# A change to a kernel

A Trainium2 kernel in Tile. Each change is traced through the code before it is run; then its result is given, and at the end why.

## The inputs

From the reference program:

~~~python
kernel_name = 'mk_macaron_d1_jaxref_r4_f21ebb'
_drawn_inputs = setup_inputs
def setup_inputs(seed: int=0):
    np.random.seed(seed)
    _w = jnp.asarray
    def _L0_attn_setup():
        import math
        import jax, jax.numpy as jnp
        import numpy as np
        K_TOP = 8
        D_HEAD = 32
        def causal_topk_adjacency(x, K):
            B, T, D = x.shape
            sim = jnp.einsum('btd,bsd->bts', x, x) / math.sqrt(D)
            causal = jnp.tril(jnp.ones((T, T), dtype=bool), k=-1)
            neg = jnp.finfo(sim.dtype).min
            sim_m = jnp.where(causal[None], sim, neg)
            vals, idx = jax.lax.top_k(sim_m, K)
            valid = (vals > neg).astype(x.dtype)
            b = jnp.arange(B)[:, None, None]
            t = jnp.arange(T)[None, :, None]
            A = jnp.zeros((B, T, T), x.dtype).at[b, t, idx].max(valid)
            return A
        key = jax.random.key(seed)
        ks = jax.random.split(key, 3)
        B, T, D = (2, 1024, 256)
        x = jax.random.normal(ks[0], (B, T, D), dtype=jnp.float32)
        W_q = jax.random.normal(ks[1], (D_HEAD, D), dtype=jnp.float32) * (1.0 / math.sqrt(D))
        W_k = jax.random.normal(ks[2], (D_HEAD, D), dtype=jnp.float32) * (1.0 / math.sqrt(D))
        gain = jnp.ones((D,), dtype=jnp.float32)
        bias = jnp.zeros((D,), dtype=jnp.float32)
        log_mix = jnp.zeros((), dtype=jnp.float32)
        log_scale = jnp.zeros((), dtype=jnp.float32)
        return {'x': x, 'W_q': W_q, 'W_k': W_k, 'gain': gain, 'bias': bias, 'log_mix': log_mix, 'log_scale': log_scale}
    _L0_attn_in = _L0_attn_setup()
    def _L0_ffn_setup():
        import jax, jax.numpy as jnp
        import numpy as np
        DIM = 256
        N_EXPERTS = 8
        D_FF = 512
        TOP_K = 2
        key = jax.random.key(seed)
        ks = jax.random.split(key, 5)
        s = 0.02
        return {'x': jax.random.normal(ks[0], (2, 512, DIM), dtype=jnp.float32), 'gate_w': jax.random.normal(ks[1], (N_EXPERTS, DIM), dtype=jnp.float32) * s, 'w1': jax.random.normal(ks[2], (N_EXPERTS, D_FF, DIM), dtype=jnp.float32) * s, 'w2': jax.random.normal(ks[3], (N_EXPERTS, DIM, D_FF), dtype=jnp.float32) * s, 'w3': jax.random.normal(ks[4], (N_EXPERTS, D_FF, DIM), dtype=jnp.float32) * s}
    _L0_ffn_in = _L0_ffn_setup()
    _d = {'L0_attn_x': _L0_attn_in['x'], 'L0_attn_W_q': _L0_attn_in['W_q'], 'L0_attn_W_k': _L0_attn_in['W_k'], 'L0_attn_gain': _L0_attn_in['gain'], 'L0_attn_bias': _L0_attn_in['bias'], 'L0_attn_log_mix': _L0_attn_in['log_mix'], 'L0_attn_log_scale': _L0_attn_in['log_scale'], 'L0_ffn_gate_w': _L0_ffn_in['gate_w'], 'L0_ffn_w1': _L0_ffn_in['w1'], 'L0_ffn_w2': _L0_ffn_in['w2'], 'L0_ffn_w3': _L0_ffn_in['w3']}
    _x0 = _d['L0_attn_x']
    _d['L0_attn_x'] = jax.random.normal(jax.random.fold_in(jax.random.key(seed), 1), (8, 512, 256), dtype=_x0.dtype)
    del _x0
    return _d
def setup_inputs(seed=0):
    import zlib
    import numpy as np
    out = dict(_drawn_inputs(seed))
    spreads = {'L0_attn_gain': (1.0, 0.2), 'L0_attn_bias': (0.0, 0.1)}
    factors = {'L0_ffn_gate_w': 3.228, 'L0_ffn_w1': 2.873, 'L0_ffn_w2': 2.877, 'L0_ffn_w3': 2.881}
    for name, (base, spread) in spreads.items():
        noise = np.random.default_rng([zlib.crc32(name.encode()), seed]).standard_normal(out[name].shape)
        drawn = base * np.exp(spread * noise) if base else spread * noise
        out[name] = jnp.asarray(drawn.astype(out[name].dtype))
    for name, factor in factors.items():
        out[name] = (out[name] * factor).astype(out[name].dtype)
    return out
~~~

## The kernel

This version passes the check below. Parts that the changes do not touch are left out, as marked.

~~~python
import math
from contextlib import ExitStack, nullcontext
import concourse.bass as bass
import concourse.tile as tile
from concourse import mybir
from concourse.masks import make_identity
from concourse._compat import with_exitstack
F32 = mybir.dt.float32
I32 = mybir.dt.int32
U32 = mybir.dt.uint32
AF = mybir.ActivationFunctionType
ALU = mybir.AluOpType
AX = mybir.AxisListType
PSUM = bass.MemoryType.PSUM
DRAM = bass.MemoryType.DRAM
P = 128
SLOTS = 256
PAD = SLOTS
EPS = 1e-5
NEG = -3.4028234663852886e38
HIT = 3.0e38
MASKED = -1.0e9
# ... lines 23 to 37 left out
):
    nc = tc.nc
    B, T, D = x.shape
    DH = wqT.shape[1]
    E = gwT.shape[1]
    KD = D // P
    FF = wexp.shape[1] // (3 * KD)
    KF = FF // P
    NC = T // P
    NJ = B * NC
    N = B * T
    NH = SLOTS // P
    def most_tiles(m):
        return (2 * m + E * (SLOTS - 1)) // SLOTS
    def least_full(m):
        return max((2 * m - E * (SLOTS - 1) + SLOTS - 1) // SLOTS, 0)
    NT = most_tiles(N)
    NG = NT * NH
    const = ctx.enter_context(tc.tile_pool(name="const", bufs=1))
    dram = ctx.enter_context(tc.tile_pool(name="dram", bufs=1, space=DRAM))
    wpool = ctx.enter_context(tc.tile_pool(name="wpool", bufs=3))
    work = ctx.enter_context(tc.tile_pool(name="work", bufs=2))
    small = ctx.enter_context(tc.tile_pool(name="small", bufs=4))
    route_pool = ctx.enter_context(tc.tile_pool(name="route", bufs=1))
    ps_h = ctx.enter_context(tc.tile_pool(name="ps_h", bufs=3, space=PSUM))
    ps_x = ctx.enter_context(tc.tile_pool(name="ps_x", bufs=1, space=PSUM))
    ps_y = ctx.enter_context(tc.tile_pool(name="ps_y", bufs=1, space=PSUM))
    ps_a = ctx.enter_context(tc.tile_pool(name="ps_a", bufs=3, space=PSUM))
    ident = const.tile([P, P], F32, tag="ident", name="ident")
    make_identity(nc, ident)
    ones = const.tile([P, P], F32, tag="ones", name="ones")
    nc.vector.memset(ones, 1.0)
    zeros = const.tile([P, D], F32, tag="zeros", name="zeros")
    nc.vector.memset(zeros, 0.0)
    before = const.tile([P, P], F32, tag="before", name="before")
# ... lines 73 to 75 left out
    def iota(name, shape, pattern, base=0, channel_multiplier=0):
        t = const.tile(shape, F32, tag=name, name=name)
        nc.gpsimd.iota(
            t, pattern=pattern, base=base, channel_multiplier=channel_multiplier, allow_small_or_imprecise_dtypes=True
        )
        return t
# ... lines 82 to 90 left out
    HALF = B // 2 * NC
    keep = const.tile([P, E, HALF], F32, tag="keep", name="keep")
    nc.vector.memset(keep, 1.0)
    nc.vector.memset(keep[:, :, 0:1], 0.0)
    gw_sb = const.tile([P, KD, E], F32, tag="gw_sb", name="gw_sb")
    nc.scalar.dma_start(gw_sb, gwT.rearrange("(k p) e -> p k e", p=P))
    gmean = const.tile([P, E], F32, tag="gmean", name="gmean")
    pgm = ps_a.tile([P, E], F32, tag="pa", name="pgm")
# ... lines 99 to 101 left out
    gwc = const.tile([P, KD, E], F32, tag="gwc", name="gwc")
    nc.vector.tensor_sub(gwc, gw_sb, gmean.unsqueeze(1).to_broadcast([P, KD, E]))
    wkq_sb = const.tile([P, KD, P // DH, DH], F32, tag="wkq_sb", name="wkq_sb")
    gain_sb = const.tile([P, D], F32, tag="gain_sb", name="gain_sb")
    bias_sb = const.tile([P, D], F32, tag="bias_sb", name="bias_sb")
    mix_in = const.tile([P, 1], F32, tag="mix_in", name="mix_in")
    scale_in = const.tile([P, 1], F32, tag="scale_in", name="scale_in")
    mix = const.tile([P, 1], F32, tag="mix", name="mix")
    rest = const.tile([P, 1], F32, tag="rest", name="rest")
    mix_gain = const.tile([P, D], F32, tag="mix_gain", name="mix_gain")
    scale = const.tile([P, 1], F32, tag="scale", name="scale")
    def load_parameters():
        for n in range(P // DH):
            nc.sync.dma_start(wkq_sb[:, :, n, :], (wqT if n % 2 else wkT).rearrange("(k p) h -> p k h", p=P))
        nc.sync.dma_start(gain_sb, gain.to_broadcast([P, D]))
        nc.sync.dma_start(bias_sb, bias.to_broadcast([P, D]))
        nc.sync.dma_start(mix_in, log_mix.to_broadcast([P, 1]))
        nc.sync.dma_start(scale_in, log_scale.to_broadcast([P, 1]))
    def derive_parameters():
        nc.scalar.activation(mix, mix_in, AF.Sigmoid)
        nc.vector.tensor_scalar(rest, mix, -1.0, 1.0, ALU.mult, ALU.add)
        nc.vector.tensor_scalar(mix_gain, gain_sb, mix, None, ALU.mult)
        sp_abs = const.tile([P, 1], F32, tag="sp_abs", name="sp_abs")
        nc.vector.scalar_tensor_tensor(sp_abs, scale_in, -1.0, scale_in, ALU.mult, ALU.min)
        sp_exp = const.tile([P, 1], F32, tag="sp_exp", name="sp_exp")
        nc.scalar.activation(sp_exp, sp_abs, AF.Exp)
        sp_log = const.tile([P, 1], F32, tag="sp_log", name="sp_log")
        nc.scalar.activation(sp_log, sp_exp, AF.Ln, bias=1.0)
        nc.vector.scalar_tensor_tensor(scale, scale_in, 0.0, sp_log, ALU.max, ALU.add)
        nc.vector.tensor_scalar(scale, scale, 0.01, None, ALU.add)
    first = []
    for i in range(2):
        t = const.tile([P, 2 * P], F32, tag=f"first{i}", name=f"first{i}")
        nc.vector.memset(t[:, P:], -MASKED)
        first.append(t)
    later = const.tile([P, P], F32, tag="later", name="later")
# ... lines 138 to 141 left out
    for i in range(2):
        t = const.tile([P, T], F32, tag=f"queries{i}", name=f"queries{i}")
        nc.vector.memset(t, 0.0)
        queries.append(t)
    def moments(mv, src, chunks, name):
        stats = small.tile([P, NC, 6], F32, tag="stats", name=f"stats_{name}_{chunks[0]}")
        for c in chunks:
            nc.vector.bn_stats(stats[:, c, :], src[:, c, :])
            nc.vector.bn_aggr(mv[:, c, :], stats[:, c, :])
    def inverse_root(y, var, name):
        n = var.shape[-1]
        v = small.tile([P, n], F32, tag="ln_v", name=f"v_{name}")
        nc.vector.tensor_scalar(v, var, EPS, None, ALU.add)
        half = small.tile([P, n], I32, tag="ln_half", name=f"half_{name}")
        nc.vector.tensor_scalar(half, v.bitcast(I32), 1, None, ALU.logical_shift_right)
        guess = small.tile([P, n], I32, tag="ln_guess", name=f"guess_{name}")
        nc.vector.tensor_scalar(guess, half, -1.0, float(0x5F3759DF), ALU.mult, ALU.add)
        last = guess.bitcast(F32)
        for i in range(3):
            if i == 1:
                yield
            a = small.tile([P, n], F32, tag="ln_a", name=f"a{i}_{name}")
            nc.vector.scalar_tensor_tensor(a, last, -0.5, v, ALU.mult, ALU.mult)
            nc.vector.tensor_mul(a, a, last)
            z = y if i == 2 else small.tile([P, n], F32, tag=f"ln_y{i}", name=f"y{i}_{name}")
            nc.vector.scalar_tensor_tensor(z, a, 1.5, last, ALU.add, ALU.mult)
            last = z
    def normalised(src, mv, y, name):
        xn = work.tile([P, NC, D], F32, tag="xn", name=f"xn_{name}", bufs=3)
        for c in range(NC):
            nc.vector.tensor_scalar(
                xn[:, c, :], src[:, c, :], mv[:, c, 0:1], y[:, c : c + 1], ALU.subtract, ALU.mult
            )
        return xn
    def transposed(xn, name):
        xnT = work.tile([P, KD, T], F32, tag="xnT", name=f"xnT_{name}")
        for k in range(KD):
            pt = ps_a.tile([P, 512], F32, tag="pa", name=f"pt_{name}_{k}")
            for c in range(NC):
                nc.tensor.transpose(pt[:, c * P : (c + 1) * P], xn[:, c, k * P : (k + 1) * P], ident)
            nc.scalar.copy(xnT[:, k, :], pt[:, :T])
        return xnT
    class Ffn:
        def __init__(self, name, i):
            self.name, self.row_of = name, row_of[i]
            self.base = PAD + i * N
            def state(tag, shape):
                return const.tile(shape, F32, tag=f"{tag}_{name}", name=f"{tag}_{name}")
# ... lines 190 to 198 left out
            self.tiles = state("tiles", [P, 1])
            for t in (self.count, self.offset, self.table, self.owner, self.done):
                nc.gpsimd.memset(t, 0.0)
        def gates(self, b, columns):
            pg = ps_a.tile([P, NC, E], F32, tag="pa", name=f"pg_{self.name}_{b}")
            for c in range(NC):
                for k in range(KD):
                    nc.tensor.matmul(
                        pg[:, c, :],
                        lhsT=columns[:, k, c * P : (c + 1) * P],
                        rhs=gwc[:, k, :],
                        start=(k == 0),
                        stop=(k == KD - 1),
                    )
            nc.scalar.copy(self.logits[:, :, b * NC : (b + 1) * NC], pg.rearrange("p c e -> p e c"))
    rows_d = dram.tile([PAD + 2 * N, D], F32, tag="rows_d", name="rows_d")
    def clear_rows():
        for t in (rows_d, out):
            nc.sync.dma_start(
                t[:PAD, :].rearrange("(h p) d -> p h d", p=P), zeros.unsqueeze(1).to_broadcast([P, PAD // P, D])
            )
    def seq_rows(t, ffn, b):
        return t[ffn.base + b * T : ffn.base + (b + 1) * T, :].rearrange("(c p) d -> p c d", p=P)
    def ffn_begin(b, src, ffn):
        name = f"{ffn.name}_{b}"
        nc.sync.dma_start(seq_rows(out, ffn, b), src)
        mv = small.tile([P, NC, 2], F32, tag="mv", name=f"mv_{name}")
        columns = transposed(src, name)
        moments(mv, src, range(NC // 2), name)
        yield
        ffn.gates(b, columns)
        moments(mv, src, range(NC // 2, NC), name)
        y = ffn.rstd[:, b * NC : (b + 1) * NC]
        yield
        yield from inverse_root(y, mv[:, :, 1], name)
        yield
        xn = normalised(src, mv, y, name)
        nc.sync.dma_start(seq_rows(rows_d, ffn, b), xn)
        yield
    sizes = {}
    def route(ffn, s0, S, select, times=False):
        name = f"{ffn.name}_{s0}"
        J = S * NC
        ids = most_tiles((s0 + S) * T)
        ng = ids * NH
        js = slice(s0 * NC, s0 * NC + J)
        def rt(shape, tag, dt=F32):
            n = math.prod(shape[1:])
            room = route_pool.tile([P, sizes.setdefault(tag, n)], dt, tag=tag, name=f"{tag}_{name}")
            axes = "abc"[: len(shape) - 1]
            kinds = dict(zip(axes, shape[1:]))
            return room[:, :n].rearrange(f"p ({' '.join(axes)}) -> p {' '.join(axes)}", **kinds)
        def jb(t):
            return t.unsqueeze(1).to_broadcast([P, E, J])
        def eb(t):
            return t.unsqueeze(2).to_broadcast([P, E, J])
        def over_experts(dst, src, op):
            nc.vector.tensor_reduce(dst, src.rearrange("p e j -> p j e"), AX.X, op)
        def flat(t):
            return t.rearrange("p e j -> p (e j)")
        logits = ffn.logits[:, :, js]
        picks, tops = [], []
        left = logits
        for i in range(2):
# ... lines 263 to 272 left out
            if i == 0:
                left = rt([P, E, J], "left")
                nc.vector.scalar_tensor_tensor(left, pick, NEG, logits, ALU.mult, ALU.add)
            picks.append(pick)
            tops.append(top)
# ... lines 278 to 281 left out
        yield
        if not times:
            yield
        pc = ps_a.tile([P, 2, E * J], F32, tag="pa", name=f"pc_{name}")
        for i, lhsT in enumerate((before, ones)):
            nc.tensor.matmul(pc[:, i, :], lhsT=lhsT, rhs=flat(both), start=True, stop=True)
        starts = rt([P, E, J], "starts")
        nc.vector.tensor_copy(starts, keep[:, :, :J])
# ... lines 290 to 293 left out
        upto = rt([P, E, J], "upto")
        nc.vector.tensor_tensor_scan(flat(upto), flat(starts), flat(chunk), 0.0, ALU.mult, ALU.add)
        yield
        place = rt([P, E, J], "place")
        nc.vector.tensor_sub(flat(place), flat(upto), pc[:, 1, :])
        nc.vector.tensor_add(flat(place), flat(place), pc[:, 0, :])
        yield
        rows = rt([P, S + 1, E], "rows")
# ... lines 302 to 309 left out
        tiles = rt([P, S + 1, E], "tiles")
# ... lines 311 to 314 left out
        nc.vector.tensor_sub(opens[:, 1:, :], tiles[:, 1:, :], tiles[:, :S, :])
        opened = rt([P, S + 1, E], "opened")
        nc.vector.tensor_tensor_scan(
            flat(opened), ones[:, : (S + 1) * E], flat(opens), 0.0, ALU.mult, ALU.add
# ... lines 319 to 322 left out
        def by_expert(t):
            return t.rearrange("p s e -> p e s")
# ... lines 325 to 355 left out
        wts = rt([P, 2, J], "wts")
        den = rt([P, J], "den")
        nc.vector.tensor_scalar(den, e2, 1.0, None, ALU.add)
        nc.vector.reciprocal(den, den)
        nc.vector.tensor_scalar(wts[:, 0, :], den, 0.5, None, ALU.mult)
        nc.vector.tensor_mul(wts[:, 1, :], e2, wts[:, 0, :])
        yield
        def spread(t):
            return t.unsqueeze(3).to_broadcast([P, E, S, NC])
        by_seq = place.rearrange("p e (s c) -> p e s c", c=NC)
        dest = rt([P, E, S, NC], "dest")
        nc.vector.tensor_tensor(dest, by_seq, spread(until), ALU.is_ge)
        nc.vector.tensor_mul(dest, dest, spread(diff))
        nc.vector.tensor_add(dest, dest, spread(offs[:, :, :S]))
        nc.vector.scalar_tensor_tensor(dest, dest, float(SLOTS), by_seq, ALU.mult, ALU.add)
        yield
        slot = rt([P, 2, J], "slot", I32)
# ... lines 373 to 386 left out
        nc.vector.tensor_sub(value, ffn.row_of[:, :, js], cell)
        if select.kind != "rest":
            yield
            left_i = rt([P, E], "left_i", I32)
            nc.vector.tensor_scalar(left_i, rows_i[:, S, :], SLOTS - 1, None, ALU.bitwise_and)
            some = rt([P, E], "some")
            nc.vector.tensor_scalar(some, left_i, float(P if select.kind == "last" else SLOTS - 1), None, ALU.is_lt)
            partial = rt([P, E], "partial")
            nc.vector.tensor_add(partial, offs[:, :, S], tiles[:, S, :])
            nc.vector.tensor_mul(partial, partial, some)
            nc.vector.tensor_scalar(partial, partial, -1.0, part_of, ALU.add, ALU.is_equal)
            nc.vector.tensor_reduce(ffn.part, partial, AX.X, ALU.add)
            nc.vector.tensor_tensor(ffn.full, part_of, opened[:, S, E - 1 : E], ALU.is_lt)
            nc.vector.tensor_sub(ffn.full, ffn.full, ffn.part)
        yield
        pl = ps_a.tile([P, 2, ng], F32, tag="pa", name=f"pl_{name}")
        R = 4
        def chunks(t, r):
            return t.rearrange("p i j -> p (i j)")[:, r : r + R].unsqueeze(2)
        def multiply(r, in_lane, put):
            for q in range(R):
                nc.tensor.matmul(
                    pl, lhsT=in_lane[:, q, :], rhs=put[:, q, :, :ng], start=(r + q == 0), stop=(r + q == 2 * J - 1)
                )
        choice = select.choose()
        built = []
        for r in range(0, 2 * J, R):
            if len(built) > 1:
                multiply(*built.pop(0))
            in_lane = small.tile([P, R, P], F32, tag="in_lane", name=f"in_lane_{name}_{r}", bufs=3)
            nc.vector.tensor_tensor(
                in_lane, lane_of.unsqueeze(1).to_broadcast([P, R, P]), chunks(lane, r).to_broadcast([P, R, P]),
                ALU.is_equal,
            )
            in_group = small.tile([P, R, NG], F32, tag="in_group", name=f"in_group_{name}_{r}", bufs=2)
            nc.vector.tensor_tensor(
                in_group[:, :, :ng], group_of[:, :ng].unsqueeze(1).to_broadcast([P, R, ng]),
                chunks(group, r).to_broadcast([P, R, ng]), ALU.is_equal,
            )
            if not times:
                yield
                if built:
                    multiply(*built.pop(0))
            put = small.tile([P, R, 2, NG], F32, tag="put", name=f"put_{name}_{r}", bufs=3)
            (nc.gpsimd if times else nc.vector).tensor_mul(
                put[:, :, 0, :ng], in_group[:, :, :ng], chunks(value, r).to_broadcast([P, R, ng])
            )
            if times:
                for q in range(R):
                    w = wts.rearrange("p i j -> p (i j)")[:, r + q : r + q + 1]
                    nc.scalar.activation(put[:, q, 1, :ng], in_group[:, q, :ng], AF.Copy, scale=w)
            else:
                nc.vector.tensor_mul(put[:, :, 1, :ng], in_group[:, :, :ng], chunks(wts, r).to_broadcast([P, R, ng]))
            built.append((r, in_lane, put))
            next(choice, None)
            yield
        if not times:
            yield
        while built:
            multiply(*built.pop(0))
            if built:
                yield
        yield from choice
        yield
        known = ffn.table[:, :, :ids, :]
        nc.vector.tensor_add(known, known, pl.rearrange("p n (t h) -> p n t h", h=NH))
        yield
        yield from select.give(ids)
    class Select:
        def __init__(self, ffn, s0, p0, p1, kind, others=None):
            self.ffn, self.p0, self.take, self.kind = ffn, p0, p1 - p0, kind
            self.others, self.shared = others, NT - p0 if others else 0
            self.name = f"{ffn.name}_s{s0}"
            self.tokens = self.wslot = self.wrow = self.ends = None
        def rt(self, shape, tag):
            return route_pool.tile(shape, F32, tag=f"sel_{tag}", name=f"{tag}_{self.name}")
        def choose(self):
            ffn, take, name = self.ffn, self.take, self.name
            free = self.rt([P, 2], "free")
            nc.vector.tensor_scalar(free[:, 0:1], ffn.done, -1.0, 1.0, ALU.mult, ALU.add)
            if self.kind != "rest":
                nc.vector.tensor_mul(free[:, 0:1], free[:, 0:1], ffn.full)
            nc.vector.tensor_copy(free[:, 1:2], ffn.part if self.kind == "last" else ffn.done)
            yield
            pk = ps_a.tile([P, 2, 2], F32, tag="pa", name=f"pk_{name}")
            for i, lhsT in enumerate((before, ones)):
                nc.tensor.matmul(pk[:, i, :], lhsT=lhsT, rhs=free, start=True, stop=True)
            yield
            rank = self.rt([P, 2, 2], "rank")
            nc.vector.tensor_copy(rank, pk)
            spot = self.rt([P, 2], "spot")
            if self.kind == "last":
                nc.vector.tensor_add(spot[:, 0:1], rank[:, 0, 1:2], rank[:, 1, 0:1])
                nc.vector.tensor_sub(spot[:, 0:1], spot[:, 0:1], rank[:, 0, 0:1])
                nc.vector.scalar_tensor_tensor(
                    spot[:, 0:1], spot[:, 0:1], free[:, 1:2], rank[:, 0, 0:1], ALU.mult, ALU.add
                )
                nc.vector.tensor_add(free[:, 0:1], free[:, 0:1], free[:, 1:2])
                self.ends = const.tile([P, 2], I32, tag=f"ends_{name}", name=f"ends_{name}")
# ... lines 486 to 488 left out
                )
            elif self.others:
                nc.vector.tensor_scalar(spot[:, 1:2], self.others.ffn.tiles, -float(self.p0), 0.0, ALU.add, ALU.max)
                nc.vector.tensor_add(spot[:, 0:1], rank[:, 0, 0:1], spot[:, 1:2])
            else:
                nc.vector.tensor_copy(spot[:, 0:1], rank[:, 0, 0:1])
            self.visit = self.rt([P, NT], "visit")
            nc.vector.tensor_scalar(
                self.visit[:, :take], tile_of[:, :take], spot[:, 0:1], free[:, 0:1], ALU.is_equal, ALU.mult
            )
            if self.kind == "full":
# ... lines 500 to 502 left out
            self.owners = self.rt([P, P], "owners")
            nc.vector.tensor_scalar(self.owners, ones, ffn.owner, float(P), ALU.mult, ALU.mult)
            yield
            pw = ps_a.tile([P, NT], F32, tag="pa", name=f"pw_{name}")
            nc.tensor.matmul(pw[:, :take], lhsT=self.owners, rhs=self.visit[:, :take], start=True, stop=True)
            yield
            wrow = const.tile([P, take], I32, tag=f"wrow_{name}", name=f"wrow_{name}")
            n = self.shared
            if n:
                nc.vector.tensor_add(wrow[:, :n], pw[:, :n], self.others.wrow[:, self.others.take - n :])
            nc.vector.tensor_scalar(wrow[:, n:], pw[:, n:take], part_of, None, ALU.add)
            self.wrow = wrow
        def give(self, ids):
            ffn, take, name = self.ffn, self.take, self.name
            pT = ps_a.tile([P, 2, NH, P], F32, tag="pa", name=f"pT_{name}")
# ... lines 518 to 524 left out
            po = ps_a.tile([P, 2, NH, take], F32, tag="pa", name=f"po_{name}")
# ... lines 526 to 531 left out
            tokens = const.tile([P, NH, take], I32, tag=f"tokens_{name}", name=f"tokens_{name}")
            wslot = const.tile([P, NH, take], F32, tag=f"wslot_{name}", name=f"wslot_{name}")
# ... lines 534 to 544 left out
    def gather(dst, table, index):
        nc.gpsimd.indirect_dma_start(
            out=dst,
            out_offset=None,
            in_=table,
            in_offset=bass.IndirectOffsetOnAxis(ap=index.bitcast(U32), axis=0),
        )
    class ExpertTile:
        def __init__(self, i, tokens, select, columns):
            self.name, self.i, self.routed, self.columns = f"{select.name}_{i}", i, select, columns
            self.rows_d, self.acc_d = (t[: select.ffn.base + tokens, :] for t in (rows_d, out))
            self.w = None
            self.place = lambda pool, shape, tag, name, **kw: pool.tile(shape, F32, tag=tag, name=name, **kw)
        def fetch_weights(self):
            i, w = self.i, self.place(wpool, [P, 3 * KD * FF], tag="w", name=f"w_{self.name}")
            row = nc.sync.value_load(self.routed.wrow[0:1, i : i + 1], min_val=0, max_val=(E - 1) * P)
            nc.sync.dma_start(w, wexp[bass.ds(row, P), :])
            self.w1 = w[:, : KD * FF].rearrange("p (k f) -> p k f", k=KD)
            self.w3 = w[:, KD * FF : 2 * KD * FF].rearrange("p (k f) -> p k f", k=KD)
            self.w2 = w[:, 2 * KD * FF :].rearrange("p (k d) -> p k d", k=KF)
            self.w = w
        def fetch_rows(self):
            self.rows = []
            for h, c in enumerate(self.columns):
                xr = self.place(wpool, [P, D], tag=f"xr{h}", name=f"xr{h}_{self.name}")
                gather(xr, self.rows_d, self.routed.tokens[:, c : c + 1])
                self.rows.append(xr)
        def turn(self):
            pt = self.place(ps_x, [P, KD, SLOTS], tag="px", name=f"ptx_{self.name}")
            for k in range(KD):
                for h, xr in enumerate(self.rows):
                    nc.tensor.transpose(pt[:, k, h * P : (h + 1) * P], xr[:, k * P : (k + 1) * P], ident)
            self.xT = self.place(work, [P, KD, SLOTS], tag="xT", name=f"xT_{self.name}")
            nc.vector.tensor_copy(self.xT, pt)
        def up(self, f, half=None):
            slots = slice(0, SLOTS) if half is None else slice(half * P, (half + 1) * P)
            if f == 0 and not half:
# ... lines 582 to 595 left out
        def down(self, h):
            if h == 0:
                self.py = self.place(ps_y, [P, NH, D], tag="py", name=f"py_{self.name}")
            for f in range(KF):
                nc.tensor.matmul(
                    self.py[:, h, :],
                    lhsT=self.g[:, f, h * P : (h + 1) * P],
                    rhs=self.w2[:, f, :],
                    start=(f == 0),
                    stop=(f == KF - 1),
                )
        def put(self, h):
            c = slice(self.columns[h], self.columns[h] + 1)
            y = self.place(work, [P, D], tag=f"y{h}", name=f"y{h}_{self.name}", bufs=3)
# ... lines 610 to 619 left out
    def attention(b, x1):
        mv = small.tile([P, NC, 2], F32, tag="mv", name=f"mv_at_{b}")
# ... lines 622 to 624 left out
        y = small.tile([P, NC], F32, tag="ln_y", name=f"y_at_{b}")
# ... lines 626 to 628 left out
        xn = normalised(x1, mv, y, f"at_{b}")
        own = work.tile([P, NC, D], F32, tag="own", name=f"own_{b}")
# ... lines 631 to 636 left out
        pq = ps_a.tile([P, 512], F32, tag="pa", name=f"pq_{b}")
# ... lines 638 to 642 left out
        kq = work.tile([P, T], F32, tag="kq", name=f"kq_{b}")
# ... lines 644 to 648 left out
        after = work.tile([P, D], F32, tag="after", name=f"after_{b}")
# ... lines 650 to 654 left out
        def similar(c):
            W = (c + 1) * P
            rows = slice(c * P, W)
            psim = ps_a.tile([P, 512], F32, tag="pa", name=f"psim_{b}_{c}")
# ... lines 659 to 662 left out
            sim = work.tile([P, T], F32, tag="sim", name=f"sim_{b}_{c}")
# ... lines 664 to 669 left out
        def choose(c):
            W, sim = (c + 1) * P, sims[c]
            top = small.tile([P, 8], F32, tag="top", name=f"top_{b}_{c}")
            nc.vector.max(top, sim[:, :W])
            hit = work.tile([P, T], F32, tag="hit", name=f"hit_{b}_{c}")
            nc.vector.match_replace(hit[:, :W], top, sim[:, :W], HIT)
            nc.vector.tensor_scalar(hit[:, :W], hit[:, :W], HIT, MASKED, ALU.is_lt, ALU.mult)
            if c == 0:
                nc.vector.tensor_tensor(hit[:, :P], hit[:, :P], later, ALU.min)
            hits[c] = hit
        def score(c):
            W, hit = (c + 1) * P, hits[c]
            psc = ps_a.tile([P, 512], F32, tag="pa", name=f"psc_{b}_{c}")
            nc.tensor.matmul(psc[:, :W], lhsT=q[:, c * P : W], rhs=kq[:, :W], start=True, stop=True)
            sc = first[b % 2] if c == 0 else work.tile([P, W], F32, tag=f"sc{c}", name=f"sc_{b}_{c}")
            nmax = small.tile([P, 1], F32, tag=f"nmax{c}", name=f"nmax_{b}_{c}")
            nc.vector.tensor_tensor_reduce(
                sc[:, :W], hit[:, :W], psc[:, :W], -1.0, HIT, ALU.add, ALU.min, nmax
            )
            scores[c] = sc, nmax
        def exponential(c):
            W = max(c + 1, 2) * P
            sc, nmax = scores[c]
            ex = work.tile([P, T], F32, tag="ex", name=f"ex_{b}_{c}")
            tot = small.tile([P, 1], F32, tag=f"tot{c}", name=f"tot_{b}_{c}")
            nc.scalar.activation(ex[:, :W], sc[:, :W], AF.Exp, bias=nmax, scale=-1.0, accum_out=tot)
            exs[c] = ex, tot
        def turn(c):
            W = max(c + 1, 2) * P
            if c == 0:
                ex, tot = exs[c]
                nc.vector.scalar_tensor_tensor(tot, ex[:, P : P + 1], float(T - 2 * P), tot, ALU.mult, ALU.add)
            pt = ps_a.tile([P, 512], F32, tag="pa", name=f"pte_{b}_{c}")
            for s in range(W // P):
                nc.tensor.transpose(pt[:, s * P : (s + 1) * P], exs[c][0][:, s * P : (s + 1) * P], ident)
            exT = work.tile([P, T], F32, tag="exT", name=f"exT_{b}_{c}")
            nc.vector.tensor_scalar(exT[:, :W], pt[:, :W], 0.0, None, ALU.max)
            exTs[c] = exT
        def message(c):
            W = max(c + 1, 2) * P
            pm = ps_a.tile([P, 512], F32, tag="pa", name=f"pm_{b}_{c}")
            for s in range(W // P):
                nc.tensor.matmul(
                    pm[:, :D],
                    lhsT=exTs[c][:, s * P : (s + 1) * P],
                    rhs=after if c == 0 and s == 1 else xn[:, s, :],
                    start=(s == 0),
                    stop=(s == W // P - 1),
                )
            part = small.tile([P, 1], F32, tag="part", name=f"part_{b}_{c}")
            nc.vector.reciprocal(part, exs[c][1])
            nc.vector.tensor_scalar(part, part, 0.0, rest, ALU.max, ALU.mult)
            msg = work.tile([P, D], F32, tag="msg", name=f"msg_{b}_{c}")
            nc.vector.scalar_tensor_tensor(msg, pm[:, :D], part, gain_sb, ALU.mult, ALU.mult)
            nc.vector.tensor_add(own[:, c, :], own[:, c, :], msg)
        steps = (similar, choose, score, exponential, turn, None, message)
        for j in range(NC + len(steps) - 1):
            for lag in (1, 3, 6, 4, 2, 0):
                if 0 <= j - lag < NC:
                    steps[lag](j - lag)
            yield
        finishing.append((b, finish(b, x1, own)))
    def finish(b, x1, own):
        while place != KF - 1:
            yield
        nc.scalar.activation(own, own, AF.Gelu)
        yield
        yield
        while age < 6:
            yield
        for c in range(0, NC, 2):
            part = slice(c, c + 2)
            nc.vector.scalar_tensor_tensor(x1[:, part, :], own[:, part, :], scale, x1[:, part, :], ALU.mult, ALU.add)
            yield
        yield
        yield from ffn_begin(b, x1, second)
    first_ffn, second = Ffn("f1", 0), Ffn("f2", 1)
    AHEAD = 3
    HALF_B = B // 2
    FIRST = 6
    assert FIRST <= least_full(HALF_B * T)
    begin = Select(first_ffn, 0, 0, FIRST, "full")
    others = Select(first_ffn, HALF_B, FIRST, NT, "rest")
    def first_complete(n):
        return max(most_tiles(n * T), FIRST + E)
    EARLY = NT - HALF_B - 1
    routes, later_tiles = {}, []
    s0, p0 = 0, EARLY
    for s1, p1 in ((3, EARLY + 6), (5, EARLY + 14), (7, EARLY + 20), (B, 2 * NT)):
        assert s1 == B or p1 - NT <= least_full(s1 * T)
        select = Select(second, s0, p0, p1, "last" if s1 == B else "full", None if s0 else others)
        routes[s1] = (second, s0, s1 - s0, select)
        later_tiles += [ExpertTile(i, s1 * T, select, (i, p1 - p0 + i)) for i in range(p1 - p0)]
        s0, p0 = s1, p1
    tiles = [ExpertTile(i, HALF_B * T, begin, (i, FIRST + i)) for i in range(FIRST)]
    tiles += [ExpertTile(i, N, others, (i, NT - FIRST + i)) for i in range(EARLY - FIRST)]
    tiles += later_tiles
    room = FF * 3 // T
    columns = []
    for b in range(B):
        if b % room == 0:
            w = wpool.tile([P, 3 * KD * FF], F32, tag="w", name=f"columns_{b}")
        columns.append(
            w[:, b % room * KD * T : (b % room + 1) * KD * T].rearrange("p (k t) -> p k t", k=KD)
        )
    xin, mv_x, shifts = [], [], [None] * B
    for i in range(2):
        mv_x.append(small.tile([P, HALF_B * NC, 2], F32, tag="mv_x", name=f"mv_x_{i}", bufs=2))
    ON_DVE = (0, 1, B - 2, B - 1)
    def load(b):
        tag, bufs = ("x1", 3) if HALF_B <= b < B - 1 else ("xin", 4)
        xb = work.tile([P, NC, D], F32, tag=tag, name=f"xin_{b}", bufs=bufs)
        nc.sync.dma_start(xb, x[b].rearrange("(c p) d -> p c d", p=P))
        xin.append(xb)
    def chunks_of(b):
        i = b % HALF_B * NC
        return slice(i, i + NC)
    def stats(b, chunks=range(NC)):
        mv = mv_x[b // HALF_B][:, chunks_of(b)]
        if b in ON_DVE:
            moments(mv, xin[b], chunks, f"x_{b}")
        else:
            for c in chunks:
                junk = small.tile([P, D], F32, tag="silu", name=f"junk_{b}_{c}")
                nc.scalar.activation(junk, xin[b][:, c, :], AF.Copy, scale=-1.0 / D, accum_out=mv[:, c, 0:1])
            for c in chunks:
                junk = small.tile([P, D], F32, tag="silu", name=f"squares_{b}_{c}")
                nc.scalar.activation(junk, xin[b][:, c, :], AF.Square, bias=mv[:, c, 0:1], accum_out=mv[:, c, 1:2])
    def keep_rows(b):
        nc.sync.dma_start(seq_rows(out, first_ffn, b), xin[b])
    def deviation(half):
        mv, y = mv_x[half], first_ffn.rstd[:, half * HALF_B * NC : (half + 1) * HALF_B * NC]
        on_act = [b for b in range(half * HALF_B, (half + 1) * HALF_B) if b not in ON_DVE]
        act = slice(on_act[0] % HALF_B * NC, (on_act[-1] % HALF_B + 1) * NC)
        nc.vector.tensor_scalar(mv[:, act, 1], mv[:, act, 1], 1.0 / D, None, ALU.mult)
        yield from inverse_root(y, mv[:, :, 1], f"x_{half}")
        shift = small.tile([P, HALF_B * NC], F32, tag="shift", name=f"shift_{half}", bufs=2)
        nc.vector.scalar_tensor_tensor(shift, mv[:, :, 0], -1.0, y, ALU.mult, ALU.mult)
        nc.vector.tensor_mul(shift[:, act], mv[:, act, 0], y[:, act])
        shifts[half] = shift
    def normalise(b, chunks=range(NC), on_dve=False):
        shift = shifts[b // HALF_B][:, chunks_of(b)]
        if chunks[0] == 0:
            normal[b] = work.tile([P, NC, D], F32, tag="xn", name=f"xn_f1_{b}", bufs=3)
        xn = normal[b]
        for c in chunks:
            y = first_ffn.rstd[:, b * NC + c : b * NC + c + 1]
            if on_dve:
                nc.vector.tensor_scalar(xn[:, c, :], xin[b][:, c, :], y, shift[:, c : c + 1], ALU.mult, ALU.add)
            else:
                nc.scalar.activation(xn[:, c, :], xin[b][:, c, :], AF.Identity, bias=shift[:, c : c + 1], scale=y)
        if chunks[-1] == NC - 1:
            nc.sync.dma_start(seq_rows(rows_d, first_ffn, b), xn)
    normal = {}
    def gates(b):
        first_ffn.gates(b, columns[b])
    routing = [
        route(first_ffn, 0, HALF_B, begin, times=True), route(first_ffn, HALF_B, HALF_B, others, times=True)
    ]
    def half():
        next(routing[0], None)
    def ready(half):
        for _ in deviation(half):
            pass
    def opening():
        for b in (HALF_B, HALF_B + 1):
            for c in range(NC):
                stats(b, (c,))
                stats(b + 2, (c,))
                yield
            keep_rows(b)
            keep_rows(b + 2)
        yield from deviation(1)
        yield
        for b in (HALF_B, HALF_B + 1):
            for c in range(0, NC, 2):
                normalise(b, (c, c + 1))
                normalise(b + 2, (c, c + 1), True)
                yield
    with tc.manual_schedule():
        def load_columns(b):
            nc.sync.dma_start(columns[b].rearrange("p k t -> p (k t)"), xT[b].rearrange("p k t -> p (k t)"))
        for b in range(HALF_B):
            load_columns(b)
            load(b)
        clear_rows()
        for b in range(HALF_B, B):
            load_columns(b)
            if b < B - 1:
                load(b)
        load_parameters()
        gates(0)
        gates(1)
        gates(2)
        stats(0)
        stats(1)
        gates(3)
        stats(2)
        stats(3)
        for b in range(HALF_B):
            keep_rows(b)
        for _ in range(6):
            half()
        ready(0)
        half()
        half()
        for b in range(HALF_B):
            normalise(b)
            gates(HALF_B + b)
            half()
        load(B - 1)
        while routing[0].gi_frame is not None:
            if begin.wrow is not None and tiles[0].w is None:
                tiles[0].fetch_weights()
            half()
        routing.pop(0)
        derive_parameters()
    WAIT = 2
    waiting = []
    finishing = []
    ended = 0
    at = 0
    age = 6
    def begun():
        nonlocal age
        for b in range(B):
            while not waiting or waiting[0][0] > at:
                yield
            age = 0
            yield from attention(b, waiting.pop(0)[1])
    attending = begun()
    apart = const.tile([P, 1], F32, tag="apart", name="apart")
    def finish_on():
        nonlocal ended
        if finishing:
            b, steps = finishing[0]
            next(steps, None)
            if steps.gi_frame is None:
                finishing.pop(0)
                ended = b + 1
                if ended in routes:
                    routing.append(route(*routes[ended]))
    def route_on():
        if sides <= 3:
            return
        for _ in range(2 if shifts[1] is not None and others.tokens is None else 1):
            if routing and next(routing[0], None) is None and routing[0].gi_frame is None:
                routing.pop(0)
    place = 0
    opening_on = opening()
    opened = False
    sides = 0
    def side(i):
        nonlocal place, age, opened, sides
        sides += 1
        place, age = i, age + 1
        opened = next(opening_on, True)
        route_on()
        finish_on()
        next(attending, None)
    fetched = 0
    def fetch(last):
        nonlocal fetched
        while fetched < min(last + 1, len(tiles)) and tiles[fetched].routed.tokens is not None:
            if tiles[fetched].w is None:
                tiles[fetched].fetch_weights()
            tiles[fetched].fetch_rows()
            fetched += 1
    def complete_rows(k):
        nonlocal loaded
        while loaded < B and k + 1 >= first_complete(loaded + 1) and loaded < ended + 3:
            x1 = work.tile([P, NC, D], F32, tag="x1", name=f"x1_{loaded}", bufs=3)
            load = nc.sync.dma_start(x1, seq_rows(out, first_ffn, loaded))
            tc.add_to_no_dep_group("complete rows", load.ins)
            waiting.append((max(first_complete(loaded + 1) - 1 + WAIT, k + 1), x1))
            loaded += 1
    loaded = 0
    WHOLE = EARLY + (2 * N - E * P) // SLOTS
    SOME = EARLY + 2 * N // SLOTS
    HALVES = NT + (2 * N + E * (P - 1)) // SLOTS
    with tc.manual_schedule():
        fetch(AHEAD - 1)
        tiles[0].turn()
        for at, t in enumerate(tiles[:WHOLE]):
            for f in range(KF):
                t.up(f)
                if f + 1 < KF:
                    side(f)
            while fetched <= at + 1:
                fetch(at + 1)
                if fetched <= at + 1:
# ... lines 961 to 965 left out
            t.down(1)
            add = t.put(0)
            if fetched == at + AHEAD and tiles[fetched].routed.wrow is not None and tiles[fetched].w is None:
                tiles[at + AHEAD].fetch_weights()
            nc.gpsimd.memset(apart, 0.0)
            other = t.put(1)
            tc.declare_no_dep(other.ins, add.ins, reason="other rows")
            fetch(at + AHEAD)
            complete_rows(at)
            side(KF + 1)
    assert not routing and not finishing and next(attending, None) is None and attending.gi_frame is None
    ends = [
        nc.values_load(select.ends[0:1, i : i + 1], min_val=0, max_val=2 * NT) for i in range(2)
    ]
    rooms = {}
    BACK = {"w": 3, "xr0": 3, "xr1": 3, "xT": 2, "px": 1, "g": 2, "ph": 3, "silu": 4, "py": 1, "y0": 3, "y1": 3}
    def place(pool, shape, tag, name, **kw):
        known = rooms.setdefault(tag, [])
        if len(known) < BACK[tag]:
            known.append(pool.tile(shape, F32, tag=tag, name=name, **kw))
        else:
            known.append(known[-BACK[tag]])
        return known[-1]
    for t in tiles[WHOLE:]:
        t.place = place
    for i in range(BACK["y1"]):
        place(work, [P, D], tag="y1", name=f"y1_{i}", bufs=3)
    adds = {}
    def half_tile(at, h):
        t = tiles[at]
        with tc.manual_schedule():
            if h == 0:
                fetch(at + AHEAD - 1)
            for f in range(KF):
                t.up(f, h)
            if h == 0 and at + 1 < len(tiles):
                tiles[at + 1].turn()
            t.down(h)
# ... lines 1004 to 1008 left out
    def from_here(at):
        if at == len(tiles):
            return
        with tc.If(ends[1] > at) if at >= SOME else nullcontext():
            half_tile(at, 0)
            if at < HALVES:
                with tc.If(ends[0] > at):
                    half_tile(at, 1)
            from_here(at + 1)
# ... lines 1018 to 1030 left out
):
# ... lines 1032 to 1034 left out
    def up(w):
        e, f, d = w.shape
        return np.asarray(w).transpose(0, 2, 1).reshape(e, d // P, P, f).transpose(0, 2, 1, 3).reshape(e * P, -1)
# ... lines 1038 to 1053 left out
    args = [
        nc.dram_tensor(k, a.shape, mybir.dt.from_np(a.dtype), kind="ExternalInput").ap() for k, a in arrays.items()
    ]
    args.append(nc.dram_tensor("out_0", (PAD + 2 * b * t, d), F32, kind="ExternalOutput").ap())
# ... lines 1058 to 1062 left out
~~~

## The check

Each version is built for the chip and then run in the instruction-level simulator with its race detector on. The run must end, and the outputs must be finite and agree with the reference within bounds. A version can fail by a data race, a semaphore race, a deadlock, NaN or inf, wrong values, a read of memory that it has not written, or a refusal by the build. The simulator fills memory that was never written with NaN and refuses most reads of bytes that still belong to an earlier tile. Tile gives a tile its slot at its first write; tiles of one tag take their slots in the order in which the code first writes them, while other ready work may be reordered; a deadlock over slots is found when the kernel is built.

## Change 1, to the kernel above

~~~diff
--- before.py
+++ after.py
@@ -236,7 +236,7 @@
         nc.sync.dma_start(seq_rows(rows_d, ffn, b), xn)
         yield
     sizes = {}
-    def route(ffn, s0, S, select, times=False):
+    def route(ffn, s0, S, select, times=False, share=False):
         name = f"{ffn.name}_{s0}"
         J = S * NC
         ids = most_tiles((s0 + S) * T)
@@ -431,12 +431,12 @@
             (nc.gpsimd if times else nc.vector).tensor_mul(
                 put[:, :, 0, :ng], in_group[:, :, :ng], chunks(value, r).to_broadcast([P, R, ng])
             )
-            if times:
+            if share:
                 for q in range(R):
                     w = wts.rearrange("p i j -> p (i j)")[:, r + q : r + q + 1]
                     nc.scalar.activation(put[:, q, 1, :ng], in_group[:, q, :ng], AF.Copy, scale=w)
             else:
-                nc.vector.tensor_mul(put[:, :, 1, :ng], in_group[:, :, :ng], chunks(wts, r).to_broadcast([P, R, ng]))
+                (nc.gpsimd if times else nc.vector).tensor_mul(put[:, :, 1, :ng], in_group[:, :, :ng], chunks(wts, r).to_broadcast([P, R, ng]))
             built.append((r, in_lane, put))
             next(choice, None)
             yield
@@ -775,7 +775,7 @@
     xin, mv_x, shifts = [], [], [None] * B
     for i in range(2):
         mv_x.append(small.tile([P, HALF_B * NC, 2], F32, tag="mv_x", name=f"mv_x_{i}", bufs=2))
-    ON_DVE = (0, 1, B - 2, B - 1)
+    ON_DVE = range(HALF_B)
     def load(b):
         tag, bufs = ("x1", 3) if HALF_B <= b < B - 1 else ("xin", 4)
         xb = work.tile([P, NC, D], F32, tag=tag, name=f"xin_{b}", bufs=bufs)
@@ -799,91 +799,95 @@
         nc.sync.dma_start(seq_rows(out, first_ffn, b), xin[b])
     def deviation(half):
         mv, y = mv_x[half], first_ffn.rstd[:, half * HALF_B * NC : (half + 1) * HALF_B * NC]
-        on_act = [b for b in range(half * HALF_B, (half + 1) * HALF_B) if b not in ON_DVE]
-        act = slice(on_act[0] % HALF_B * NC, (on_act[-1] % HALF_B + 1) * NC)
-        nc.vector.tensor_scalar(mv[:, act, 1], mv[:, act, 1], 1.0 / D, None, ALU.mult)
+        if half:
+            nc.vector.tensor_scalar(mv[:, :, 1], mv[:, :, 1], 1.0 / D, None, ALU.mult)
         yield from inverse_root(y, mv[:, :, 1], f"x_{half}")
         shift = small.tile([P, HALF_B * NC], F32, tag="shift", name=f"shift_{half}", bufs=2)
-        nc.vector.scalar_tensor_tensor(shift, mv[:, :, 0], -1.0, y, ALU.mult, ALU.mult)
-        nc.vector.tensor_mul(shift[:, act], mv[:, act, 0], y[:, act])
+        nc.vector.scalar_tensor_tensor(shift, mv[:, :, 0], 1.0 if half else -1.0, y, ALU.mult, ALU.mult)
         shifts[half] = shift
-    def normalise(b, chunks=range(NC), on_dve=False):
+    def normalise(b, chunks=range(NC)):
         shift = shifts[b // HALF_B][:, chunks_of(b)]
         if chunks[0] == 0:
             normal[b] = work.tile([P, NC, D], F32, tag="xn", name=f"xn_f1_{b}", bufs=3)
         xn = normal[b]
         for c in chunks:
             y = first_ffn.rstd[:, b * NC + c : b * NC + c + 1]
-            if on_dve:
-                nc.vector.tensor_scalar(xn[:, c, :], xin[b][:, c, :], y, shift[:, c : c + 1], ALU.mult, ALU.add)
-            else:
-                nc.scalar.activation(xn[:, c, :], xin[b][:, c, :], AF.Identity, bias=shift[:, c : c + 1], scale=y)
+            nc.scalar.activation(xn[:, c, :], xin[b][:, c, :], AF.Identity, bias=shift[:, c : c + 1], scale=y)
         if chunks[-1] == NC - 1:
             nc.sync.dma_start(seq_rows(rows_d, first_ffn, b), xn)
     normal = {}
     def gates(b):
         first_ffn.gates(b, columns[b])
-    routing = [
-        route(first_ffn, 0, HALF_B, begin, times=True), route(first_ffn, HALF_B, HALF_B, others, times=True)
+    halves = [
+        route(first_ffn, 0, HALF_B, begin, times=True),
+        route(first_ffn, HALF_B, HALF_B, others, times=True, share=True),
     ]
-    def half():
-        next(routing[0], None)
+    def half(i):
+        next(halves[i], None)
     def ready(half):
         for _ in deviation(half):
             pass
     def opening():
-        for b in (HALF_B, HALF_B + 1):
-            for c in range(NC):
-                stats(b, (c,))
-                stats(b + 2, (c,))
+        for b in range(HALF_B, B):
+            for c in range(0, NC, 2):
+                normalise(b, (c, c + 1))
                 yield
             keep_rows(b)
-            keep_rows(b + 2)
-        yield from deviation(1)
-        yield
-        for b in (HALF_B, HALF_B + 1):
-            for c in range(0, NC, 2):
-                normalise(b, (c, c + 1))
-                normalise(b + 2, (c, c + 1), True)
-                yield
+    steps = [
+        [(gates, 0)],
+        [(stats, 0), (gates, 1)],
+        [(stats, 1), (gates, 2)],
+        [(stats, 2), (gates, 3)],
+        [(half, 0), (stats, 3), (gates, 4)],
+        [(half, 0), (stats, 4)],
+        [(half, 0), (stats, 5)],
+        [(half, 0), (gates, 5)],
+        [(ready, 0), (half, 0)],
+        [(half, 0)],
+        [(half, 0)],
+        [(half, 0), (gates, 6)],
+        [(half, 0), (keep_rows, 0), (normalise, 0), (load, B - 1)],
+        [(half, 0), (gates, 7), (normalise, 1)],
+        [(half, 0), (normalise, 2)],
+        [(half, 0), (normalise, 3)],
+        [(half, 0), (half, 1), (stats, 6)],
+        [(half, 0), (half, 1)],
+        [(half, 0), (half, 1), (stats, 7)],
+        [(half, 0), (half, 1)],
+        [(half, 0), (half, 1)],
+        [(half, 0), (half, 1)],
+        [(half, 0), (half, 1)],
+        [(half, 0), (ready, 1), (half, 1)],
+        [(half, 0), (half, 1)],
+        [(half, 0), (half, 1)],
+        [(half, 0), (half, 1)],
+        [(half, 0), (half, 1)],
+    ]
     with tc.manual_schedule():
         def load_columns(b):
             nc.sync.dma_start(columns[b].rearrange("p k t -> p (k t)"), xT[b].rearrange("p k t -> p (k t)"))
         for b in range(HALF_B):
             load_columns(b)
-            load(b)
+            if b:
+                load(b - 1)
+        load(HALF_B - 1)
         clear_rows()
         for b in range(HALF_B, B):
             load_columns(b)
             if b < B - 1:
                 load(b)
         load_parameters()
-        gates(0)
-        gates(1)
-        gates(2)
-        stats(0)
-        stats(1)
-        gates(3)
-        stats(2)
-        stats(3)
-        for b in range(HALF_B):
+        for step in steps:
+            for f, b in step:
+                f(b)
+        for b in range(1, HALF_B):
             keep_rows(b)
-        for _ in range(6):
-            half()
-        ready(0)
-        half()
-        half()
-        for b in range(HALF_B):
-            normalise(b)
-            gates(HALF_B + b)
-            half()
-        load(B - 1)
-        while routing[0].gi_frame is not None:
+        while halves[0].gi_frame is not None:
             if begin.wrow is not None and tiles[0].w is None:
                 tiles[0].fetch_weights()
-            half()
-        routing.pop(0)
+            half(0)
         derive_parameters()
+    routing = [halves[1]]
     WAIT = 2
     waiting = []
     finishing = []
@@ -910,18 +914,13 @@
                 if ended in routes:
                     routing.append(route(*routes[ended]))
     def route_on():
-        if sides <= 3:
-            return
-        for _ in range(2 if shifts[1] is not None and others.tokens is None else 1):
-            if routing and next(routing[0], None) is None and routing[0].gi_frame is None:
-                routing.pop(0)
+        if routing and next(routing[0], None) is None and routing[0].gi_frame is None:
+            routing.pop(0)
     place = 0
     opening_on = opening()
     opened = False
-    sides = 0
     def side(i):
-        nonlocal place, age, opened, sides
-        sides += 1
+        nonlocal place, age, opened
         place, age = i, age + 1
         opened = next(opening_on, True)
         route_on()
~~~

### Trace

1. Hunks in order.
 - `route` gains `share`.
 - The second `put` column goes to ScalarE when `share` is set. Otherwise it goes to GpSimd (`times`) or VectorE.
 - `ON_DVE` becomes `range(HALF_B)`: sequences 0–3 use `bn_stats`, 4–7 use ScalarE.
 - `deviation` and `normalise` lose their mixed slices.
 - `routing` becomes `halves`, two generators interleaved through `steps`. This touches the `route_pool` tags (bufs 1), `ps_a` tag `pa` (3 slots), `xin` (4 slots), `x1` (3 slots) and `w` (3 slots).
 - `opening` now only normalises and writes rows for 4–7.
 - The load order changes, and `route_on` loses its gate.

2. Constants: B=8, T=512, NC=4, HALF_B=4, J=16, E=8. `2 * J` is 32 and R is 4, so the lane loop makes 8 trips.

3. New operand: `(nc.gpsimd if times else nc.vector).tensor_mul(put[:, :, 1, :ng], ...)`. `put`, `in_group` and `wts` are all SBUF tiles. Of memory spaces, the Trainium skill's GPSIMD page bars that engine only from PSUM, so the operands' place is legal. The same engine writes the other column of the same tile with the same shape, so the operand closes.

4. Statistics. Sequences 4–7 give `mv[...,0]` = -mean, by `AF.Copy, scale=-1.0 / D`, and `mv[...,1]` = sum of squared deviations, by Square with that bias. `deviation(1)` multiplies all of column 1 by 1/D, and `shift` is 1.0·(-mean)·y. Half 0 holds `bn_aggr` mean and variance, and its shift is -1.0·mean·y. Both signs agree with `bias=shift, scale=y`, and values close.

5. Input slots. `xin` takes 0,1,2,3 and then 7. Is xin_0 still needed when 7 is loaded? Step 13 of `steps` runs `(keep_rows, 0), (normalise, 0), (load, B - 1)`, and `(stats, 0)` came earlier. All readers of xin_0 precede the load. `(stats, 7)` is in step 19, after it. The list order is also right: loads 0, 1, 2, then `load(HALF_B - 1)`, then 4, 5, 6, then 7.

6. Columns. `room` is 3, so `w` holds columns 0–2, 3–5 and 6–7. `tiles[0].fetch_weights()` takes the fourth `w` only after `steps`, and `(gates, 7)` is step 14. Every gate precedes it. `(half, 0)` first runs in step 5, after `(gates, 3)`. `(half, 1)` first runs in step 17, after `(gates, 7)`.

7. Shared route tags are the main question: can half 1 rewrite a one-slot tag that half 0 still reads later in program order? Half 0's call n is in step n+4 and half 1's call k in step k+16, so half 1's call k falls beside half 0's call k+12, with half 0 first.
 - Let h be the unprinted yields before the loop. The printed yields in half 0 put `wts` at call 4+h, `dest` at 5+h, `slot` and `value` at 6+h, and loop trips at 8+h through 15+h.
 - If unprinted yields all precede `wts`, half 1 rewrites `wts` beside half 0's call 16+h, one call after the last `chunks(wts, r)`.
 - `value` and `lane` follow beside 18+h.
 - One unprinted yield after `wts` would still fit, because half 0 goes first in a step. Two would not. Lines 373 to 386 are left out, so this is a narrow margin that printed lines do not break.

8. The select tags. `choose` of half 1 ("rest" skips one yield) begins at its call 7+h, beside half 0's 19+h, where `give` starts. `sel_visit` is rewritten two calls later, beside 21+h. Does `give` of half 0 still read `visit` then? The body of `give` is left out. After step 28 half 0 alone runs to its end, so only half 1's calls 1–12 are exposed. No printed line shows a late read.

9. Lane tiles: half 0's last `multiply` is at call 17+h, and half 1's first `in_lane` comes beside 19+h. `in_lane`, `in_group` and `put` therefore never mix halves.

10. PSUM slots. While half 0 holds `pl`, the others are one of `pk` or `pw` and `pc` of half 1, at most three. Half 1's `pl` is first written in its third trip, beside 21+h, after half 0's `nc.vector.tensor_add(known, known, pl...)` at 18+h. No fourth open tile of `pa` appears among the printed allocations.

11. `rstd`. Who writes half 1's columns before they are read? Steps 17–23 make seven `half(1)` calls, and step 24 runs `(ready, 1)` before the eighth. The old code made six before `ready(0)`. For half 1, `sides <= 3` left sides 4–9, also six, before deviation finished. So only six early calls were exercised, and the new order asks that the seventh not read `rstd`. The likely reader, which works on `e2`, is in left-out lines 319 to 322. A seventh-call reader would consume unwritten bytes, but no printed line places it there. Half 0 gets `ready(0)` before its fifth call, which is earlier than before.

12. Later phase. `opening` needs eight sides for rows 4–7 plus one more to finish the last `keep_rows`. The first tile of `others` is tile 6, fetched no earlier than about tile 3 at three or more sides each, so its gather follows the row writes in code. `begin` scatters only into `out[: PAD + 4*T]`, apart from the rows of 4–7. The `x1` slots of 4–6 are released by `normalise` and `keep_rows` long before `complete_rows` starts at k = 13.

13. Names: `routing = [halves[1]]` is set before `route_on` runs. `sides` and `opened` have no printed use that breaks. Second-half routes queue behind `halves[1]`, so those do not interleave.

14. Weighing: every printed dependency closes. The riskiest new accesses are half 1's one-slot rewrites, closed by the twelve-call lag of `steps` on visible yields, and the `rstd` read after seven calls, which hidden lines decide. If that read is early, the failure would be unwritten memory. If the lag is short, it would be a slot deadlock at build. Neither follows from what is printed, so a pass is the likelier forecast.

Verdict before the run: it passes the check (chance of passing: 62 in 100).

### Result

The version passed the check.

## Why change 1 passed

A near version deadlocked:

~~~text
DeadlockException: Deadlock detected!
Tile xin_7_447 (needed by I-448, InstDMACopy from kernel.py::782) is waiting for a slot of tag 'xin' of pool 'work' (bufs=4); all of that tag's slots are held by xin_0_184, xin_1_187, xin_2_190, xin_3_192.
If the tiles on a line above must be live at the same time, raise bufs= for their tag or give some of them another tag.
  line 1057, in kernel: with tile.TileContext(nc) as tc:
~~~

From that version to this one:

~~~diff
--- before.py
+++ after.py
@@ -847,5 +847,5 @@
         [(half, 0)],
         [(half, 0), (gates, 6)],
-        [(half, 0), (normalise, 0), (load, B - 1)],
+        [(half, 0), (keep_rows, 0), (normalise, 0), (load, B - 1)],
         [(half, 0), (gates, 7), (normalise, 1)],
         [(half, 0), (normalise, 2)],
@@ -881,5 +881,5 @@
             for f, b in step:
                 f(b)
-        for b in range(HALF_B):
+        for b in range(1, HALF_B):
             keep_rows(b)
         while halves[0].gi_frame is not None:
~~~

The place most easily broken is the fifth allocation of tag `xin`, which has `bufs=4`. Sequences 0 to 3 fill the four slots, and `load(B - 1)` asks for a fifth. Under `tc.manual_schedule()` each engine keeps the order written, so the load, an `nc.sync` DMA, can take xin_0's slot only if every `nc.sync` access to xin_0 is written before it. The accesses to xin_0 are `(stats, 0)`, `keep_rows(0)`, an `nc.sync` DMA which copies `xin[b]` to `out`, and `normalise(0)`.

This version writes `[(half, 0), (keep_rows, 0), (normalise, 0), (load, B - 1)]`, so the slot is free by then. The later loop `for b in range(1, HALF_B)` keeps only rows 1 to 3, whose tiles nobody replaces.

The near version left `keep_rows(0)` in the loop after `steps`, behind the load. The load waited for xin_0, whose release waited for a row copy written after the load. The message names this: `xin_7_447` waits while xin_0 to xin_3 hold all four slots. The rule comes from the code's order and the message: where `tc.manual_schedule()` fixes an engine's order, that engine's last access to a tile must be written before its first write of the tile that needs its slot. Tile found the cycle while building, so that version gives no program for a chip.

The trace in hindsight. The forecast was right, and step 5 decided it: it lists `(keep_rows, 0), (normalise, 0), (load, B - 1)` and closes with all readers of xin_0 ahead of the load. That is the dependency the near version broke, though step 14 ranked other accesses as riskier.

The counts of step 10 hold: `built` is popped when `len(built) > 1`, first at the third trip, so two entries are left after the eight trips and are multiplied at 16+h and 17+h. By then `choice`, with its four printed yields, is spent, so one `yield` follows and `known` is at 18+h.

Steps 7, 8 and 11 rested on left-out lines; the pass settles their doubts for this build in the simulator.

To carry over. When loads into a tag with few slots are moved within a manually scheduled stretch, check that every access to the tile being replaced, outgoing copies included, is written before the load that needs its slot.
